# A change to a kernel

A Trainium2 kernel in raw Bass. Each change is traced through the code before it is run; then its result is given, and at the end why.

## The kernel

This version passes the check below.

~~~python
import concourse.bass as bass
from concourse import mybir
from contextlib import ExitStack
FP32 = mybir.dt.float32
FP32R = mybir.dt.float32r
INT32 = mybir.dt.int32
ALU = mybir.AluOpType
ACT = mybir.ActivationFunctionType
P = 128
B = 512
D = 128
F = 27
FP = 32
NCTX = 16
NPAIR = F * (F - 1) // 2
H1, H2 = 512, 256
J1, J2 = H1 // P, H2 // P
CH = B // P
NS = 4
NQ = P // NS
GB = 2
GF = 4
N_PICK = 8
IDS_PARTS = [(0, 1), (1, 3), (3, N_PICK)]
RING = 15
SPLITS = 3
ROW_CHUNKS = 3
ACT_HOT = 2
KT = 4
REPEATED = range(3, 6)
SLOTS = [
    (9, range(0, 8, 2), range(19, 23)),
    (10, range(7, 11), range(23, 27)),
    (19, range(12, 20, 2), range(0, 4)),
    (16, range(11, 19, 2), range(6, 10))]
ROWS = [F + len(REPEATED)] * 3 + [F]
FR = ROWS[0]
M_GRAM = 32 * (NS - 1) + FR
def position(row):
    return row if row < F else REPEATED[row - F]
def pair_places():
    places = {}
    for g, (split, left, right) in enumerate(SLOTS):
        for t in range(KT):
            for row in range(ROWS[g]):
                m, n = position(row), (left if row < split else right)[t]
                if m != n:
                    places.setdefault((min(m, n), max(m, n)), (32 * g + row, t))
    assert len(places) == NPAIR
    return places
PAIR_AT = pair_places()
CTX_ROWS = 32 - ROWS[3]
CTX_AT = [(row, min(CTX_ROWS, NCTX - row), 96 + ROWS[3], row // CTX_ROWS) for row in range(0, NCTX, CTX_ROWS)]
def plan_features(rows):
    order = sorted(range(F), key=lambda f: (rows[f], f))
    return sorted(order[:N_PICK]) + sorted(order[N_PICK:])
GATHER_POS = range(N_PICK, F)
GROUPS = [range(a, min(a + GF, F)) for a in range(N_PICK, F, GF)]
GRAMS_OF_CHUNK = 4
STEP_Q = NQ // GRAMS_OF_CHUNK
BANK_Q = STEP_Q // GB
BANK_COLS = BANK_Q * NS * F
assert BANK_COLS <= 512
def turns(chunk, first=0, end=len(GROUPS)):
    return [("turn", chunk, k) for k in range(first, end)]
def grams(chunk, first=0, end=GRAMS_OF_CHUNK):
    return [("gram", chunk * GRAMS_OF_CHUNK + i) for i in range(first, end)]
def layer(n, chunk):
    return [(f"layer{n}", chunk)]
def weave(*runs):
    return [step for run in runs for step in run]
def picks(first, end):
    return [("pick", i) for i in range(first, end)]
STEPS = weave(
    picks(0, 4), turns(0, 0, 1), picks(4, 5), turns(0, 1, 2), picks(5, 6), turns(0, 2, 3), picks(6, 7), turns(0, 3, 4),
    picks(7, N_PICK), turns(0, 4),
    grams(0, 0, 2), turns(1, 0, 1), grams(0, 2, 3), turns(1, 1, 3), grams(0, 3, 4), turns(1, 3),
    grams(1, 0, 2), turns(2, 0, 1), grams(1, 2, 3), layer(1, 0), turns(2, 1, 2), grams(1, 3), layer(2, 0), turns(2, 2, 3),
    layer(3, 0), layer(1, 1), turns(2, 3, 4), layer(2, 1), turns(2, 4), layer(3, 1),
    grams(2, 0, 2), turns(3, 0, 1), grams(2, 2, 3), turns(3, 1, 2), grams(2, 3), turns(3, 2, 3),
    layer(1, 2), turns(3, 3, 4), layer(2, 2), layer(3, 2), turns(3, 4),
    grams(3), layer(1, 3), layer(2, 3), layer(3, 3))
FILLS = [s for s in STEPS if s[0] in ("pick", "turn")]
def on_act(step):
    return step[0] == "pick" or step[2] % 2 == 1
def evicted(step):
    return sum(1 for s in FILLS[:FILLS.index(step) + 1] if on_act(s) == on_act(step))
def turned_at(step):
    return sum(1 for s in FILLS[:FILLS.index(step) + 1] if s[0] == "turn")
def build(nc, ids, ids_t, tables, feature, ctx_t, w1, b1, w2, b2, w3, out):
    with ExitStack() as stack:
        def sbuf(name, shape, dt=FP32):
            return stack.enter_context(nc.sbuf_tensor(name, shape, dt))
        def psum(name, shape):
            return stack.enter_context(nc.psum_tensor(name, shape, FP32))
        def sem(name):
            return stack.enter_context(nc.semaphore(name))
        picked = [tables[feature[pos]] for pos in range(N_PICK)]
        blocks = [-(-t.shape[0] // P) for t in picked]
        parts = [t.shape[0] // b for t, b in zip(picked, blocks)]
        assert all(p * b == t.shape[0] for p, b, t in zip(parts, blocks, picked))
        first_block = [sum(blocks[:i]) for i in range(N_PICK + 1)]
        max_blocks = max(blocks)
        spread = P - 16
        idx = sbuf("idx", [P, CH, F], INT32)
        ids_all = sbuf("ids_all", [P, N_PICK, B], INT32)
        row_of = {b: sbuf(f"row_of_{b}", [P, b]) for b in sorted(set(blocks))}
        minus_row = {b: sbuf(f"minus_row_{b}", [P, b]) for b in sorted(set(blocks))}
        table = sbuf("table", [P, 2, max_blocks, D])
        table_hi = sbuf("table_hi", [P, SPLITS, max_blocks, D], FP32R)
        table_lo = sbuf("table_lo", [P, SPLITS, max_blocks, D], FP32R)
        hot = sbuf("hot", [P, RING, B], FP32R)
        distance = sbuf("distance", [P, ACT_HOT, B])
        ident = sbuf("ident", [P, P])
        rows = sbuf("rows", [P, ROW_CHUNKS, len(GATHER_POS), D])
        emb = sbuf("emb", [P, CH, NQ, NS, FP])
        z = sbuf("z", [P, KT, B])
        w1s = sbuf("w1s", [P, KT, H1])
        w2s = sbuf("w2s", [P, J1, H2])
        w3s = sbuf("w3s", [P, J2])
        b1s = sbuf("b1s", [P, J1])
        b2s = sbuf("b2s", [P, J2])
        h1 = sbuf("h1", [P, 2, J1, P])
        h2 = sbuf("h2", [P, 2, J2, P])
        y = sbuf("y", [1, B])
        turn_bank = [psum(f"turn_bank_{i}", [P, GF, P]) for i in range(2)]
        gram = psum("gram", [P, 2 * GB, 512])
        hidden = [psum(f"hidden_{i}", [P, 4, P]) for i in range(2)]
        ids_in = sem("ids_in")
        ids_all_in = [sem(f"ids_all_in_{part}") for part in range(len(IDS_PARTS))]
        table_in = [sem(f"table_in_{i}") for i in range(2)]
        gathered = [[sem(f"gathered_{c}_{k}") for k in range(len(GROUPS))] for c in range(CH)]
        rows_numbered = sem("rows_numbered")
        rows_negated = sem("rows_negated")
        ident_zeroed = sem("ident_zeroed")
        ident_made = sem("ident_made")
        emb_zeroed = sem("emb_zeroed")
        repeated = sem("repeated")
        z_zeroed = sem("z_zeroed")
        z_based = [sem(f"z_based_{e}") for e in ("dve", "act")]
        hi_written = sem("hi_written")
        lo_written = sem("lo_written")
        hot_dve = sem("hot_dve")
        hot_act = sem("hot_act")
        distance_written = sem("distance_written")
        hot_used = sem("hot_used")
        weights_in = sem("weights_in")
        turned = sem("turned")
        emb_act = sem("emb_act")
        emb_dve = sem("emb_dve")
        gram_done = sem("gram_done")
        z_dve = sem("z_dve")
        z_act = sem("z_act")
        l1_done = sem("l1_done")
        h1_written = sem("h1_written")
        l2_done = sem("l2_done")
        h2_written = sem("h2_written")
        l3_done = sem("l3_done")
        y_written = sem("y_written")
        out_stored = sem("out_stored")
        n_weight_dmas = 5 + len(CTX_AT)
        block = stack.enter_context(nc.Block())
        def ids_part(i):
            return next(k for k, (a, e) in enumerate(IDS_PARTS) if a <= i < e)
        def act_blocks(i):
            return range(blocks[i] - ACT_HOT, blocks[i])
        def hot_slot(i, k):
            return (first_block[i] + k) % RING
        def evict_turn(engine, copy, step):
            _, c, k = step
            group = GROUPS[k]
            engine.wait_ge(turned, turned_at(step))
            return copy(emb[:, c, :, :, group[0]:group[-1] + 1],
                        turn_bank[FILLS.index(step) % 2][:, 0:len(group), :].rearrange("p f (s q) -> p q s f", s=NS))
        def evict_gram(engine, copy, based, i, quadrants):
            c, part = divmod(i, GRAMS_OF_CHUNK)
            bank, col = (i % 2) * GB, c * P + part * STEP_Q
            def move(s, g, rows, columns):
                src = gram[32 * s:32 * s + rows, bank:bank + GB, 0:BANK_COLS].rearrange(
                    "p k (q s n) -> p k q s n", q=BANK_Q, s=NS)[:, :, :, s, columns[0]:columns[-1] + 1:columns.step]
                dst = z[32 * g:32 * g + rows, :, col + s * NQ:col + s * NQ + STEP_Q]
                return copy(dst.rearrange("p t (k q) -> p k q t", k=GB), src)
            for s in quadrants:
                for g, (_, _, right) in enumerate(SLOTS):
                    last = move(s, g, ROWS[g], right)
            last.then_inc(based, 1)
            engine.wait_ge(based, i + 1)
            for s in quadrants:
                for g, (split, left, _) in enumerate(SLOTS):
                    last = move(s, g, split, left)
            return last
        @block.sync
        def _(sp):
            def load_table(i):
                if i >= 2:
                    sp.wait_ge(lo_written, i - 1)
                view = picked[i].rearrange("(p b) d -> p b d", b=blocks[i])
                for a, e in ((0, spread), (spread, parts[i])):
                    sp.dma_start(table[a:e, i % 2, 0:blocks[i], :], view[a:e, :, :]).then_inc(table_in[i % 2], 16)
            def load_ids(part):
                a, e = IDS_PARTS[part]
                sp.dma_start(ids_all[:, a:e, :].rearrange("p i b -> p (i b)"),
                             ids_t[0:1, a * B:e * B].to_broadcast([P, (e - a) * B])).then_inc(ids_all_in[part], 16)
            sp.dma_start(idx[:, :, :], ids.rearrange("(c p) f -> p c f", p=P)).then_inc(ids_in, 16)
            load_ids(0)
            load_table(0)
            load_ids(1)
            load_table(1)
            load_ids(2)
            for i in range(2, N_PICK):
                load_table(i)
            sp.dma_start(w1s[:, :, :], w1).then_inc(weights_in, 16)
            sp.dma_start(w2s[:, :, :], w2.rearrange("(t p) n -> p t n", p=P)).then_inc(weights_in, 16)
            sp.dma_start(w3s[:, :], w3).then_inc(weights_in, 16)
            sp.dma_start(b1s[:, :], b1).then_inc(weights_in, 16)
            sp.dma_start(b2s[:, :], b2).then_inc(weights_in, 16)
            sp.wait_ge(z_zeroed, 1)
            for row, k, part, t in CTX_AT:
                sp.dma_start(z[part:part + k, t, :], ctx_t[row:row + k, :]).then_inc(weights_in, 16)
            sp.wait_ge(y_written, CH)
            sp.dma_start(out, y[:, :]).then_inc(out_stored, 16)
            sp.wait_ge(out_stored, 16)
        @block.gpsimd
        def _(pool):
            for b in row_of:
                nc.gpsimd.iota(row_of[b][:, :], pattern=[[1, b]], base=0, channel_multiplier=b,
                               allow_small_or_imprecise_dtypes=True).then_inc(rows_numbered, 1)
            nc.gpsimd.memset(ident[:, :], 0.0).then_inc(ident_zeroed, 1)
            pool.wait_ge(ident_zeroed, 1)
            nc.gpsimd.affine_select(out=ident[:, :], in_=ident[:, :], compare_op=ALU.not_equal, fill=1.0,
                                    base=0, pattern=[[-1, P]], channel_multiplier=1).then_inc(ident_made, 1)
            nc.gpsimd.memset(z[:, :, :], 0.0).then_inc(z_zeroed, 1)
            pool.wait_ge(ids_in, 16)
            for c in range(CH):
                for k, group in enumerate(GROUPS):
                    if c >= ROW_CHUNKS:
                        pool.wait_ge(turned, turned_at(("turn", c - ROW_CHUNKS, k)))
                    for pos in group:
                        f = feature[pos]
                        pool.indirect_dma_start(
                            out=rows[:, c % ROW_CHUNKS, pos - N_PICK, :], out_offset=None, in_=tables[f][:, :],
                            in_offset=bass.IndirectOffsetOnAxis(ap=idx[:, c, f:f + 1], axis=0),
                        ).then_inc(gathered[c][k], 16)
        @block.vector
        def _(dve):
            def make_hot(i):
                dve.wait_ge(ids_all_in[ids_part(i)], 16)
                n = parts[i]
                for k in range(blocks[i]):
                    if k in act_blocks(i):
                        continue
                    if first_block[i] + k >= RING:
                        dve.wait_ge(hot_used, first_block[i] + k - RING + 1)
                    nc.vector.tensor_scalar(hot[0:n, hot_slot(i, k), :], ids_all[0:n, i, :],
                                            row_of[blocks[i]][0:n, k:k + 1], None, ALU.is_equal).then_inc(hot_dve, 1)
            def split_low(i):
                n = parts[i]
                dve.wait_ge(hi_written, i + 1)
                if i >= SPLITS:
                    dve.wait_ge(hot_used, first_block[i - SPLITS + 1])
                nc.vector.tensor_tensor(table_lo[0:n, i % SPLITS, 0:blocks[i], :], table[0:n, i % 2, 0:blocks[i], :],
                                        table_hi[0:n, i % SPLITS, 0:blocks[i], :].bitcast(FP32),
                                        ALU.subtract).then_inc(lo_written, 1)
            def repeat(c):
                if c == 0:
                    dve.wait_ge(emb_act, evicted(("pick", REPEATED[-1])))
                nc.vector.tensor_copy(emb[:, c, :, :, F:FR],
                                      emb[:, c, :, :, REPEATED[0]:REPEATED[-1] + 1]).then_inc(repeated, 1)
            nc.vector.memset(emb[:, :, :, :, FR:FP].rearrange("p c q s f -> p (c q s) f"), 0.0).then_inc(emb_zeroed, 1)
            dve.wait_ge(rows_numbered, len(row_of))
            make_hot(0)
            split_low(0)
            split_low(1)
            for step in STEPS:
                if step[0] == "pick":
                    i = step[1]
                    if i + 1 < N_PICK:
                        make_hot(i + 1)
                    if i + 2 < N_PICK:
                        split_low(i + 2)
                    if i == N_PICK - 1:
                        repeat(0)
                elif step[0] == "turn" and not on_act(step):
                    evict_turn(dve, nc.vector.tensor_copy, step).then_inc(emb_dve, 1)
                elif step[0] == "gram":
                    if step[1] == 0:
                        dve.wait_ge(z_zeroed, 1)
                    dve.wait_ge(gram_done, step[1] + 1)
                    evict_gram(dve, nc.vector.tensor_copy, z_based[0], step[1], (0, 1)).then_inc(z_dve, 1)
                    c, part = divmod(step[1], GRAMS_OF_CHUNK)
                    if part == 0 and c + 1 < CH:
                        repeat(c + 1)
        @block.scalar
        def _(act):
            def split_high(i):
                n = parts[i]
                act.wait_ge(table_in[i % 2], 32 * (i // 2 + 1))
                if i >= SPLITS:
                    act.wait_ge(hot_used, first_block[i - SPLITS + 1])
                nc.scalar.copy(table_hi[0:n, i % SPLITS, 0:blocks[i], :], table[0:n, i % 2, 0:blocks[i], :]).then_inc(
                    hi_written, 1)
            def make_hot(i):
                n = parts[i]
                act.wait_ge(ids_all_in[ids_part(i)], 16)
                for d, k in enumerate(act_blocks(i)):
                    if i >= 1:
                        act.wait_ge(hot_act, ACT_HOT * (i - 1) + d + 1)
                    nc.scalar.activation(distance[0:n, d, :], ids_all[0:n, i, :], ACT.Abs,
                                         bias=minus_row[blocks[i]][0:n, k:k + 1]).then_inc(distance_written, 1)
                for d, k in enumerate(act_blocks(i)):
                    if first_block[i] + k >= RING:
                        act.wait_ge(hot_used, first_block[i] + k - RING + 1)
                    act.wait_ge(distance_written, ACT_HOT * i + d + 1)
                    nc.scalar.activation(hot[0:n, hot_slot(i, k), :], distance[0:n, d, :], ACT.Relu,
                                         bias=1.0, scale=-1.0).then_inc(hot_act, 1)
            act.wait_ge(rows_numbered, len(row_of))
            for b in row_of:
                nc.scalar.mul(minus_row[b][:, :], row_of[b][:, :], -1.0).then_inc(rows_negated, 1)
            split_high(0)
            act.wait_ge(rows_negated, len(row_of))
            make_hot(0)
            split_high(1)
            for step in STEPS:
                if step[0] == "pick":
                    i = step[1]
                    fill = FILLS.index(step)
                    if i + 1 < N_PICK:
                        make_hot(i + 1)
                    act.wait_ge(hot_used, first_block[i + 1])
                    nc.scalar.copy(
                        emb[:, :, :, :, i],
                        turn_bank[fill % 2][:, :, :].rearrange("p c (s q) -> p c q s", s=NS)).then_inc(emb_act, 1)
                    if i + 2 < N_PICK:
                        split_high(i + 2)
                elif step[0] == "turn" and on_act(step):
                    evict_turn(act, nc.scalar.copy, step).then_inc(emb_act, 1)
                elif step[0] == "gram":
                    if step[1] == 0:
                        act.wait_ge(z_zeroed, 1)
                    act.wait_ge(gram_done, step[1] + 1)
                    evict_gram(act, nc.scalar.copy, z_based[1], step[1], (2, 3)).then_inc(z_act, 1)
                elif step[0] == "layer1":
                    c = step[1]
                    if c == 0:
                        act.wait_ge(weights_in, 16 * n_weight_dmas)
                    for j in range(J1):
                        if j % 2 == 0:
                            act.wait_ge(l1_done, 2 * c + j // 2 + 1)
                        last = nc.scalar.activation(h1[:, c % 2, j, :], hidden[j // 2][:, j % 2, :], ACT.Relu,
                                                    bias=b1s[:, j:j + 1])
                    last.then_inc(h1_written, 1)
                elif step[0] == "layer2":
                    c = step[1]
                    for j in range(J2):
                        act.wait_ge(l2_done, 2 * c + j + 1)
                        last = nc.scalar.activation(h2[:, c % 2, j, :], hidden[j][:, 2, :], ACT.Relu,
                                                    bias=b2s[:, j:j + 1])
                    last.then_inc(h2_written, 1)
                elif step[0] == "layer3":
                    c = step[1]
                    act.wait_ge(l3_done, c + 1)
                    nc.scalar.copy(y[:, c * P:(c + 1) * P], hidden[0][0:1, 3, :]).then_inc(y_written, 1)
        @block.tensor
        def _(pe):
            def wait_bank(fill):
                if fill >= 2:
                    before = FILLS[fill - 2]
                    pe.wait_ge(emb_act if on_act(before) else emb_dve, evicted(before))
            pe.wait_ge(ident_made, 1)
            for step in STEPS:
                if step[0] == "pick":
                    i = step[1]
                    fill = FILLS.index(step)
                    wait_bank(fill)
                    pe.wait_ge(hi_written, i + 1)
                    n = parts[i]
                    bank = turn_bank[fill % 2][:, :, :].rearrange("p c s -> p (c s)")
                    dve_blocks = blocks[i] - ACT_HOT
                    for k in range(blocks[i]):
                        if k in act_blocks(i):
                            pe.wait_ge(hot_act, ACT_HOT * i + k - dve_blocks + 1)
                        else:
                            pe.wait_ge(hot_dve, first_block[i] - ACT_HOT * i + k + 1)
                        nc.tensor.matmul(bank, table_hi[0:n, i % SPLITS, k, :], hot[0:n, hot_slot(i, k), :],
                                         start=(k == 0), stop=False)
                    pe.wait_ge(lo_written, i + 1)
                    for k in range(blocks[i]):
                        last = nc.tensor.matmul(bank, table_lo[0:n, i % SPLITS, k, :], hot[0:n, hot_slot(i, k), :],
                                                start=False, stop=(k == blocks[i] - 1))
                        last.then_inc(hot_used, 1)
                elif step[0] == "turn":
                    _, c, k = step
                    group = GROUPS[k]
                    fill = FILLS.index(step)
                    wait_bank(fill)
                    pe.wait_ge(gathered[c][k], 16 * len(group))
                    for pos in group:
                        last = nc.tensor.transpose(turn_bank[fill % 2][:, pos - group[0], :],
                                                   rows[:, c % ROW_CHUNKS, pos - N_PICK, :], ident[:, :])
                    last.then_inc(turned, 1)
                elif step[0] == "gram":
                    i = step[1]
                    c, part = divmod(i, GRAMS_OF_CHUNK)
                    if i == 0:
                        pe.wait_ge(emb_zeroed, 1)
                    if i >= 2:
                        pe.wait_ge(z_dve, i - 1)
                        pe.wait_ge(z_act, i - 1)
                    if part == 0:
                        pe.wait_ge(repeated, c + 1)
                        own = [s for s in FILLS if s[0] == "pick" or s[1] == c]
                        pe.wait_ge(emb_act, max(evicted(s) for s in own if on_act(s)))
                        pe.wait_ge(emb_dve, max(evicted(s) for s in own if not on_act(s)))
                    for k in range(GB):
                        for qq in range(BANK_Q):
                            q = part * STEP_Q + k * BANK_Q + qq
                            last = nc.tensor.matmul(
                                gram[0:M_GRAM, (i % 2) * GB + k, qq * NS * F:(qq + 1) * NS * F],
                                emb[:, c, q, :, :].rearrange("p s f -> p (s f)")[:, 0:M_GRAM],
                                emb[:, c, q, :, 0:F], start=True, stop=True)
                    last.then_inc(gram_done, 1)
                elif step[0] == "layer1":
                    c = step[1]
                    cols = slice(c * P, (c + 1) * P)
                    if c == 0:
                        pe.wait_ge(weights_in, 16 * n_weight_dmas)
                    else:
                        pe.wait_ge(y_written, c)
                    pe.wait_ge(z_dve, GRAMS_OF_CHUNK * (c + 1))
                    pe.wait_ge(z_act, GRAMS_OF_CHUNK * (c + 1))
                    for j in range(J1):
                        for t in range(KT):
                            last = nc.tensor.matmul(hidden[j // 2][:, j % 2, :], w1s[:, t, j * P:(j + 1) * P],
                                                    z[:, t, cols], start=(t == 0), stop=(t == KT - 1))
                        if j % 2 == 1:
                            last.then_inc(l1_done, 1)
                elif step[0] == "layer2":
                    c = step[1]
                    pe.wait_ge(h1_written, c + 1)
                    for j in range(J2):
                        for t in range(J1):
                            last = nc.tensor.matmul(hidden[j][:, 2, :], w2s[:, t, j * P:(j + 1) * P],
                                                    h1[:, c % 2, t, :], start=(t == 0), stop=(t == J1 - 1))
                        last.then_inc(l2_done, 1)
                elif step[0] == "layer3":
                    c = step[1]
                    pe.wait_ge(h2_written, c + 1)
                    for t in range(J2):
                        last = nc.tensor.matmul(hidden[0][0:1, 3, :], w3s[:, t:t + 1],
                                                h2[:, c % 2, t, :], start=(t == 0), stop=(t == J2 - 1))
                    last.then_inc(l3_done, 1)
def kernel(**inputs):
    import numpy as _np
    import concourse.bacc as _bacc
    from concourse import mybir as _mybir
    from concourse.bass_utils import run_bass_kernel_spmd as _run
    nc = _bacc.Bacc("TRN2", target_bir_lowering=False, num_devices=1)
    arrays = {}
    def dram(name, a):
        a = _np.ascontiguousarray(a)
        arrays[f"in_{name}_dram"] = a
        return nc.dram_tensor(f"in_{name}_dram", a.shape, _mybir.dt.from_np(a.dtype), kind="ExternalInput").ap()
    ids = dram("ids", inputs["ids"])
    tables = [dram(f"tbl_{f}", inputs[f"tbl_{f}"]) for f in range(F)]
    feature = plan_features([t.shape[0] for t in tables])
    ids_t = dram("ids_t", _np.asarray(inputs["ids"]).T[[feature[pos] for pos in range(N_PICK)]].reshape(1, N_PICK * B))
    ctx_t = dram("ctx_t", _np.asarray(inputs["dense_ctx"]).T)
    w_top1 = _np.asarray(inputs["W_top1"])
    w1_rows = _np.zeros((P, KT, H1), w_top1.dtype)
    first_pair = [f * (F - 1) - f * (f - 1) // 2 - f - 1 for f in range(F)]
    for (m, n), (part, t) in PAIR_AT.items():
        a, b = sorted((feature[m], feature[n]))
        w1_rows[part, t] = w_top1[first_pair[a] + b]
    for row, k, part, t in CTX_AT:
        w1_rows[part:part + k, t] = w_top1[NPAIR + row:NPAIR + row + k]
    w1 = dram("W_top1", w1_rows)
    b1 = dram("b_top1", _np.asarray(inputs["b_top1"]).reshape(J1, P).T)
    w2 = dram("W_top2", inputs["W_top2"])
    b2 = dram("b_top2", _np.asarray(inputs["b_top2"]).reshape(J2, P).T)
    w3 = dram("W_top3", _np.asarray(inputs["W_top3"]).reshape(J2, P).T)
    out = nc.dram_tensor("out_0_dram", (1, B), FP32, kind="ExternalOutput").ap()
    build(nc, ids, ids_t, tables, feature, ctx_t, w1, b1, w2, b2, w3, out)
    r = _run(nc, [arrays], core_ids=[0])
    return _np.asarray(r.results[0]["out_0_dram"]).reshape(B, 1)
~~~

## The check

Each version is built for the chip and then run in the instruction-level simulator with its race detector on. The run must end, and the outputs must be finite and agree with the reference within bounds. A version can fail by a data race, a semaphore race, a deadlock, NaN or inf, wrong values, a read of memory that it has not written, or a refusal by the build. The simulator fills memory that was never written with NaN and refuses most reads of bytes that still belong to an earlier tile.

## Change 1, to the kernel above

~~~diff
--- before.py
+++ after.py
@@ -21,10 +21,12 @@
 GB = 2
 GF = 4
 N_PICK = 8
-IDS_PARTS = [(0, 1), (1, 3), (3, N_PICK)]
+IDS_PARTS = [(0, 1), (1, 2), (2, 3), (3, 5), (5, N_PICK)]
+TABLES = 3
 RING = 15
 SPLITS = 3
 ROW_CHUNKS = 3
+LEAD = 2
 ACT_HOT = 2
 KT = 4
 REPEATED = range(3, 6)
@@ -36,6 +38,8 @@
 ROWS = [F + len(REPEATED)] * 3 + [F]
 FR = ROWS[0]
 M_GRAM = 32 * (NS - 1) + FR
+ALL_MOVES = [(s, g) for s in range(NS) for g in range(len(SLOTS))]
+DVE_MOVES, ACT_MOVES = ALL_MOVES[:7], ALL_MOVES[7:]
 def position(row):
     return row if row < F else REPEATED[row - F]
 def pair_places():
@@ -81,6 +85,9 @@
     layer(1, 2), turns(3, 3, 4), layer(2, 2), layer(3, 2), turns(3, 4),
     grams(3), layer(1, 3), layer(2, 3), layer(3, 3))
 FILLS = [s for s in STEPS if s[0] in ("pick", "turn")]
+EARLY = sum(1 for s in STEPS[:STEPS.index(("gram", 0))] if s in FILLS)
+def bank_number(fill):
+    return fill % 4 if fill < EARLY else fill % 2
 def on_act(step):
     return step[0] == "pick" or step[2] % 2 == 1
 def evicted(step):
@@ -106,7 +113,7 @@
         ids_all = sbuf("ids_all", [P, N_PICK, B], INT32)
         row_of = {b: sbuf(f"row_of_{b}", [P, b]) for b in sorted(set(blocks))}
         minus_row = {b: sbuf(f"minus_row_{b}", [P, b]) for b in sorted(set(blocks))}
-        table = sbuf("table", [P, 2, max_blocks, D])
+        table = sbuf("table", [P, TABLES, max_blocks, D])
         table_hi = sbuf("table_hi", [P, SPLITS, max_blocks, D], FP32R)
         table_lo = sbuf("table_lo", [P, SPLITS, max_blocks, D], FP32R)
         hot = sbuf("hot", [P, RING, B], FP32R)
@@ -126,9 +133,11 @@
         turn_bank = [psum(f"turn_bank_{i}", [P, GF, P]) for i in range(2)]
         gram = psum("gram", [P, 2 * GB, 512])
         hidden = [psum(f"hidden_{i}", [P, 4, P]) for i in range(2)]
+        def bank_of(fill):
+            return (turn_bank + hidden)[bank_number(fill)]
         ids_in = sem("ids_in")
         ids_all_in = [sem(f"ids_all_in_{part}") for part in range(len(IDS_PARTS))]
-        table_in = [sem(f"table_in_{i}") for i in range(2)]
+        table_in = [sem(f"table_in_{i}") for i in range(TABLES)]
         gathered = [[sem(f"gathered_{c}_{k}") for k in range(len(GROUPS))] for c in range(CH)]
         rows_numbered = sem("rows_numbered")
         rows_negated = sem("rows_negated")
@@ -171,8 +180,8 @@
             group = GROUPS[k]
             engine.wait_ge(turned, turned_at(step))
             return copy(emb[:, c, :, :, group[0]:group[-1] + 1],
-                        turn_bank[FILLS.index(step) % 2][:, 0:len(group), :].rearrange("p f (s q) -> p q s f", s=NS))
-        def evict_gram(engine, copy, based, i, quadrants):
+                        bank_of(FILLS.index(step))[:, 0:len(group), :].rearrange("p f (s q) -> p q s f", s=NS))
+        def evict_gram(engine, copy, based, i, places):
             c, part = divmod(i, GRAMS_OF_CHUNK)
             bank, col = (i % 2) * GB, c * P + part * STEP_Q
             def move(s, g, rows, columns):
@@ -180,34 +189,29 @@
                     "p k (q s n) -> p k q s n", q=BANK_Q, s=NS)[:, :, :, s, columns[0]:columns[-1] + 1:columns.step]
                 dst = z[32 * g:32 * g + rows, :, col + s * NQ:col + s * NQ + STEP_Q]
                 return copy(dst.rearrange("p t (k q) -> p k q t", k=GB), src)
-            for s in quadrants:
-                for g, (_, _, right) in enumerate(SLOTS):
-                    last = move(s, g, ROWS[g], right)
+            for s, g in places:
+                last = move(s, g, ROWS[g], SLOTS[g][2])
             last.then_inc(based, 1)
             engine.wait_ge(based, i + 1)
-            for s in quadrants:
-                for g, (split, left, _) in enumerate(SLOTS):
-                    last = move(s, g, split, left)
+            for s, g in places:
+                last = move(s, g, SLOTS[g][0], SLOTS[g][1])
             return last
         @block.sync
         def _(sp):
             def load_table(i):
-                if i >= 2:
-                    sp.wait_ge(lo_written, i - 1)
+                if i >= TABLES:
+                    sp.wait_ge(lo_written, i - TABLES + 1)
                 view = picked[i].rearrange("(p b) d -> p b d", b=blocks[i])
                 for a, e in ((0, spread), (spread, parts[i])):
-                    sp.dma_start(table[a:e, i % 2, 0:blocks[i], :], view[a:e, :, :]).then_inc(table_in[i % 2], 16)
+                    sp.dma_start(table[a:e, i % TABLES, 0:blocks[i], :], view[a:e, :, :]).then_inc(table_in[i % TABLES], 16)
             def load_ids(part):
                 a, e = IDS_PARTS[part]
                 sp.dma_start(ids_all[:, a:e, :].rearrange("p i b -> p (i b)"),
                              ids_t[0:1, a * B:e * B].to_broadcast([P, (e - a) * B])).then_inc(ids_all_in[part], 16)
             sp.dma_start(idx[:, :, :], ids.rearrange("(c p) f -> p c f", p=P)).then_inc(ids_in, 16)
-            load_ids(0)
-            load_table(0)
-            load_ids(1)
-            load_table(1)
-            load_ids(2)
-            for i in range(2, N_PICK):
+            for i in range(N_PICK):
+                if i < len(IDS_PARTS):
+                    load_ids(i)
                 load_table(i)
             sp.dma_start(w1s[:, :, :], w1).then_inc(weights_in, 16)
             sp.dma_start(w2s[:, :, :], w2.rearrange("(t p) n -> p t n", p=P)).then_inc(weights_in, 16)
@@ -229,7 +233,6 @@
             pool.wait_ge(ident_zeroed, 1)
             nc.gpsimd.affine_select(out=ident[:, :], in_=ident[:, :], compare_op=ALU.not_equal, fill=1.0,
                                     base=0, pattern=[[-1, P]], channel_multiplier=1).then_inc(ident_made, 1)
-            nc.gpsimd.memset(z[:, :, :], 0.0).then_inc(z_zeroed, 1)
             pool.wait_ge(ids_in, 16)
             for c in range(CH):
                 for k, group in enumerate(GROUPS):
@@ -258,7 +261,7 @@
                 dve.wait_ge(hi_written, i + 1)
                 if i >= SPLITS:
                     dve.wait_ge(hot_used, first_block[i - SPLITS + 1])
-                nc.vector.tensor_tensor(table_lo[0:n, i % SPLITS, 0:blocks[i], :], table[0:n, i % 2, 0:blocks[i], :],
+                nc.vector.tensor_tensor(table_lo[0:n, i % SPLITS, 0:blocks[i], :], table[0:n, i % TABLES, 0:blocks[i], :],
                                         table_hi[0:n, i % SPLITS, 0:blocks[i], :].bitcast(FP32),
                                         ALU.subtract).then_inc(lo_written, 1)
             def repeat(c):
@@ -267,17 +270,17 @@
                 nc.vector.tensor_copy(emb[:, c, :, :, F:FR],
                                       emb[:, c, :, :, REPEATED[0]:REPEATED[-1] + 1]).then_inc(repeated, 1)
             nc.vector.memset(emb[:, :, :, :, FR:FP].rearrange("p c q s f -> p (c q s) f"), 0.0).then_inc(emb_zeroed, 1)
+            nc.vector.memset(z[:, :, :], 0.0).then_inc(z_zeroed, 1)
             dve.wait_ge(rows_numbered, len(row_of))
-            make_hot(0)
-            split_low(0)
-            split_low(1)
+            for i in range(LEAD):
+                make_hot(i)
+                split_low(i)
             for step in STEPS:
                 if step[0] == "pick":
                     i = step[1]
-                    if i + 1 < N_PICK:
-                        make_hot(i + 1)
-                    if i + 2 < N_PICK:
-                        split_low(i + 2)
+                    if i + LEAD < N_PICK:
+                        make_hot(i + LEAD)
+                        split_low(i + LEAD)
                     if i == N_PICK - 1:
                         repeat(0)
                 elif step[0] == "turn" and not on_act(step):
@@ -286,7 +289,7 @@
                     if step[1] == 0:
                         dve.wait_ge(z_zeroed, 1)
                     dve.wait_ge(gram_done, step[1] + 1)
-                    evict_gram(dve, nc.vector.tensor_copy, z_based[0], step[1], (0, 1)).then_inc(z_dve, 1)
+                    evict_gram(dve, nc.vector.tensor_copy, z_based[0], step[1], DVE_MOVES).then_inc(z_dve, 1)
                     c, part = divmod(step[1], GRAMS_OF_CHUNK)
                     if part == 0 and c + 1 < CH:
                         repeat(c + 1)
@@ -294,12 +297,12 @@
         def _(act):
             def split_high(i):
                 n = parts[i]
-                act.wait_ge(table_in[i % 2], 32 * (i // 2 + 1))
+                act.wait_ge(table_in[i % TABLES], 32 * (i // TABLES + 1))
                 if i >= SPLITS:
                     act.wait_ge(hot_used, first_block[i - SPLITS + 1])
-                nc.scalar.copy(table_hi[0:n, i % SPLITS, 0:blocks[i], :], table[0:n, i % 2, 0:blocks[i], :]).then_inc(
+                nc.scalar.copy(table_hi[0:n, i % SPLITS, 0:blocks[i], :], table[0:n, i % TABLES, 0:blocks[i], :]).then_inc(
                     hi_written, 1)
-            def make_hot(i):
+            def measure(i):
                 n = parts[i]
                 act.wait_ge(ids_all_in[ids_part(i)], 16)
                 for d, k in enumerate(act_blocks(i)):
@@ -307,6 +310,8 @@
                         act.wait_ge(hot_act, ACT_HOT * (i - 1) + d + 1)
                     nc.scalar.activation(distance[0:n, d, :], ids_all[0:n, i, :], ACT.Abs,
                                          bias=minus_row[blocks[i]][0:n, k:k + 1]).then_inc(distance_written, 1)
+            def make_hot(i):
+                n = parts[i]
                 for d, k in enumerate(act_blocks(i)):
                     if first_block[i] + k >= RING:
                         act.wait_ge(hot_used, first_block[i] + k - RING + 1)
@@ -316,29 +321,35 @@
             act.wait_ge(rows_numbered, len(row_of))
             for b in row_of:
                 nc.scalar.mul(minus_row[b][:, :], row_of[b][:, :], -1.0).then_inc(rows_negated, 1)
+            act.wait_ge(rows_negated, len(row_of))
+            measure(0)
             split_high(0)
-            act.wait_ge(rows_negated, len(row_of))
             make_hot(0)
-            split_high(1)
+            for i in range(1, LEAD):
+                split_high(i)
+                measure(i)
+                make_hot(i)
+            split_high(LEAD)
             for step in STEPS:
                 if step[0] == "pick":
                     i = step[1]
                     fill = FILLS.index(step)
-                    if i + 1 < N_PICK:
-                        make_hot(i + 1)
                     act.wait_ge(hot_used, first_block[i + 1])
                     nc.scalar.copy(
                         emb[:, :, :, :, i],
-                        turn_bank[fill % 2][:, :, :].rearrange("p c (s q) -> p c q s", s=NS)).then_inc(emb_act, 1)
-                    if i + 2 < N_PICK:
-                        split_high(i + 2)
+                        bank_of(fill)[:, :, :].rearrange("p c (s q) -> p c q s", s=NS)).then_inc(emb_act, 1)
+                    if i + LEAD < N_PICK:
+                        measure(i + LEAD)
+                        make_hot(i + LEAD)
+                    if i + LEAD + 1 < N_PICK:
+                        split_high(i + LEAD + 1)
                 elif step[0] == "turn" and on_act(step):
                     evict_turn(act, nc.scalar.copy, step).then_inc(emb_act, 1)
                 elif step[0] == "gram":
                     if step[1] == 0:
                         act.wait_ge(z_zeroed, 1)
                     act.wait_ge(gram_done, step[1] + 1)
-                    evict_gram(act, nc.scalar.copy, z_based[1], step[1], (2, 3)).then_inc(z_act, 1)
+                    evict_gram(act, nc.scalar.copy, z_based[1], step[1], ACT_MOVES).then_inc(z_act, 1)
                 elif step[0] == "layer1":
                     c = step[1]
                     if c == 0:
@@ -363,8 +374,9 @@
         @block.tensor
         def _(pe):
             def wait_bank(fill):
-                if fill >= 2:
-                    before = FILLS[fill - 2]
+                others = [f for f in range(fill) if bank_number(f) == bank_number(fill)]
+                if others:
+                    before = FILLS[others[-1]]
                     pe.wait_ge(emb_act if on_act(before) else emb_dve, evicted(before))
             pe.wait_ge(ident_made, 1)
             for step in STEPS:
@@ -374,7 +386,7 @@
                     wait_bank(fill)
                     pe.wait_ge(hi_written, i + 1)
                     n = parts[i]
-                    bank = turn_bank[fill % 2][:, :, :].rearrange("p c s -> p (c s)")
+                    bank = bank_of(fill)[:, :, :].rearrange("p c s -> p (c s)")
                     dve_blocks = blocks[i] - ACT_HOT
                     for k in range(blocks[i]):
                         if k in act_blocks(i):
@@ -395,7 +407,7 @@
                     wait_bank(fill)
                     pe.wait_ge(gathered[c][k], 16 * len(group))
                     for pos in group:
-                        last = nc.tensor.transpose(turn_bank[fill % 2][:, pos - group[0], :],
+                        last = nc.tensor.transpose(bank_of(fill)[:, pos - group[0], :],
                                                    rows[:, c % ROW_CHUNKS, pos - N_PICK, :], ident[:, :])
                     last.then_inc(turned, 1)
                 elif step[0] == "gram":
~~~

### Trace

1. The hunks, in order.
 - Constants: `IDS_PARTS` grows to five parts; `TABLES = 3` and `LEAD = 2` are new.
 - `ALL_MOVES[:7]` and `ALL_MOVES[7:]` divide 16 gram moves.
 - `EARLY`, `bank_number` and `bank_of` put early fills on four PSUM banks, `hidden` included.
 - `table` and `table_in` go from 2 slots to 3.
 - `evict_turn` reads `bank_of`; `evict_gram` takes (s, g) places.
 - SP: the `lo_written` threshold and the load order change.
 - Pool loses the `z` memset; DVE gains it.
 - DVE and ACT run two tables ahead. ACT's `make_hot` splits into `measure` and `make_hot`.
 - PE: `wait_bank` looks up the last fill in the same bank; pick and turn outputs use `bank_of`.

2. Table slots. Could load 3 overwrite slot 0 while it is still read? `sp.wait_ge(lo_written, i - TABLES + 1)` gives 1 for i=3, so `split_low(0)` is complete, and it waited `hi_written >= 1`. For i=7 the threshold is 5, so table 4 (slot 1) is finished. ACT waits `32 * (i // TABLES + 1)`: 32 for tables 0 to 2, 64 for 3 to 5, 96 for 6 and 7. Each load makes two increments of 16. The next load on a semaphore starts only after the earlier one was consumed, so no count is filled by a later DMA.

3. Ids parts. `ids_part` gives 0, 1, 2, 3, 3, 4, 4, 4. SP issues `load_ids(4)` after `load_table(3)`, which needs `lo_written >= 1`; that comes from DVE's prelude and needs part 0, table 0, Pool's iotas and ACT's `split_high(0)`. Every part has its own semaphore with one DMA. No cycle.

4. Prelude and lead. ACT does measure 0, high 0, hot 0, high 1, measure 1, hot 1, high 2. `measure(1)` waits `hot_act >= 1` and `>= 2`, both from `make_hot(0)`. DVE does hot 0, low 0, hot 1, low 1. At pick 0 DVE makes hot 2 and low 2; `hi_written >= 3` comes from `split_high(2)` in the prelude. At pick 3 DVE needs `hi_written >= 6`, from `split_high(5)`, which ACT issues after evicting pick 2. It waits `hot_used >= first_block[3]`, already met there, and table 5, whose load needs `lo_written >= 3`, issued at DVE's pick 0. The last lead work is at pick 5 (table 7).

5. Can the hot ring deadlock? ACT's largest wait at pick i is `first_block[i+3] - RING`. Even above `first_block[i+1]`, PE can run pick i+1, whose hot and high slices ACT has already issued. DVE's largest wait at pick i is `first_block[i+3] - 17`. It passes `first_block[i+2]` only for a table of more than 17 blocks, which the SBUF sum of step 9 excludes. Turns in between wait on fills four back, and those evictions precede. Slot reuse waits for `hot_used`, incremented by the low matmul, the last reader. Closed.

6. `table_hi` and `table_lo` keep three slots. `split_high(i+3)` waits `hot_used >= first_block[i+1]`, so the matmuls of table i are over. The low ones waited `lo_written >= i+1`, so DVE's read of that high slot is over too. `split_low(3)` waits `hot_used >= first_block[1]`. Closed.

7. Banks for fills. Before gram 0 there are 8 picks and 5 turns: `EARLY` = 13. Fills 0 to 12 use banks 0,1,2,3,... and end on 0. Fill 4 waits for fill 0. Fill 13 takes bank 1; its last user is fill 9. Fill 14 takes bank 0; its last user is fill 12. The last `hidden` users are fills 10 and 11. Could layer 1 of chunk 0 overwrite them unread? Gram 0 on PE waits for `emb_act` and `emb_dve` over all picks and chunk 0 turns, which includes both, and PE reaches layer 1 later. `start=(t == 0)` opens each layer group afresh. Shapes are both `[P, 4, P]`, one 2 KiB bank. Closed.

8. The `z` memset. The only increment of `z_zeroed` is now DVE's, value 1. SP waits before the context DMAs, DVE and ACT before gram 0's moves, and PE reads `z` after `z_dve` and `z_act`. The DVE queue meets its own wait after the memset, so it does not block. `z` is written in full before its first read.

9. Space, in bytes per partition: everything besides the three table buffers is about 175,500, and the three take 4608 per block of the largest table. Under about 208 KiB, that allows 8 blocks. The growth is 512 per block. The table sizes are not printed, so the total cannot be completed.

10. The gram split. `ALL_MOVES` runs s outer, g inner. DVE gets (0,0) to (0,3), (1,0), (1,1), (1,2); ACT gets (1,3) and all of s=2 and s=3. Do the destinations overlap? (1,3) writes `z[96:123]`; DVE's s=1 moves write partitions 0 to 93 in the same columns. Disjoint. Both passes of one place stay on one engine, with `engine.wait_ge(based, i + 1)` between them.

11. The sources of these moves: `src = gram[32 * s:32 * s + rows, bank:bank + GB, ...]`. With s=1, DVE reads partitions 32 to 61 and ACT reads partitions 32 to 58, both in banks `(i % 2) * GB` and the next. Is there an order? DVE waits `gram_done >= i+1`; ACT waits the same value. `z_based` is one semaphore per engine, and each engine waits only on its own. `z_dve` and `z_act` are waited on by PE alone. Nothing orders ACT's (1,3) against DVE's (1,0) to (1,2), in either pass.

12. Does reading against reading matter? The bytes are not changed, so an ordinary data race does not arise. The Trainium skill's PSUM page says that two different engines on one bank × 32-partition quadrant at once raise `PSUM_COLLISION`, ScalarE-read with VectorE-read included, disjoint columns included, and that colliding readers mostly get wrong data. Different quadrants of one bank are clean. The old split, (0, 1) to DVE and (2, 3) to ACT, kept the engines in separate quadrants; the new one shares quadrant 1 in all 16 grams. ACT's first right move is (1,3) while DVE is on s=0, so overlap depends on timing, but drift and the second pass leave it unordered.

13. Other PSUM pairs: PE's gram i writes the pair opposite to gram i-1 and waits for `z_dve` and `z_act` of i-2. Turn banks have one reader each, ordered by `emb_act` or `emb_dve`. Those close.

14. Weighing: slots, leads, counters and reused banks close. The one fault is the unordered DVE and ACT access to quadrant 1 of the gram banks, first met at gram 0. It is a bank conflict by the chip's rule; whether the check counts two reads as one is not settled by the printed lines. The forecast is a bank conflict, with a pass a serious alternative.

Verdict before the run: it fails with a data race (chance of passing: 45 in 100).

### Result

The version failed with a data race.

~~~text
PsumBankConflict: PSUM bank conflict (core 0): Activation READ(gram) and the earlier DVE READ(gram) both use PSUM bank 2, partitions 32-63, and nothing orders them: the earlier instruction is DVE instruction #69 and engine Activation is only synchronized with DVE instructions through #62.
Prior Instruction I-468 : DVE TensorCopy out=[dt.float32@z_set+131104:[[2048, 30], [1, 8], [512, 4]]] in=[dt.float32@gram_set+65563:[[2048, 30], [512, 2], [108, 4], [1, 4]]]  update:S[z_based_dve]++1
Current Instruction I-869 : ACT TensorCopy wait:S[gram_done]>=1 out=[dt.float32@z_set+196640:[[2048, 27], [1, 8], [512, 4]]] in=[dt.float32@gram_set+65569:[[2048, 27], [512, 2], [108, 4], [1, 4]]] 
~~~

## Trying a fix

Steps 10 to 12 found it. DVE #69 is I-468, right move (1,2); I-869 is ACT's right move (1,3). Both read bank 2, partitions 32-63, and ACT knows DVE only through #62. ACT's (1,3) needs a `z_dve` wait, placed last to keep the seven-to-nine split.

~~~diff
--- before.py
+++ after.py
@@ -40,5 +40,5 @@
 M_GRAM = 32 * (NS - 1) + FR
 ALL_MOVES = [(s, g) for s in range(NS) for g in range(len(SLOTS))]
-DVE_MOVES, ACT_MOVES = ALL_MOVES[:7], ALL_MOVES[7:]
+DVE_MOVES, ACT_MOVES = [ALL_MOVES[:7]], [ALL_MOVES[8:], ALL_MOVES[7:8]]
 def position(row):
     return row if row < F else REPEATED[row - F]
@@ -182,5 +182,5 @@
             return copy(emb[:, c, :, :, group[0]:group[-1] + 1],
                         bank_of(FILLS.index(step))[:, 0:len(group), :].rearrange("p f (s q) -> p q s f", s=NS))
-        def evict_gram(engine, copy, based, i, places):
+        def evict_gram(engine, copy, based, i, batches):
             c, part = divmod(i, GRAMS_OF_CHUNK)
             bank, col = (i % 2) * GB, c * P + part * STEP_Q
@@ -190,10 +190,13 @@
                 dst = z[32 * g:32 * g + rows, :, col + s * NQ:col + s * NQ + STEP_Q]
                 return copy(dst.rearrange("p t (k q) -> p k q t", k=GB), src)
-            for s, g in places:
-                last = move(s, g, ROWS[g], SLOTS[g][2])
-            last.then_inc(based, 1)
-            engine.wait_ge(based, i + 1)
-            for s, g in places:
-                last = move(s, g, SLOTS[g][0], SLOTS[g][1])
+            for b, places in enumerate(batches):
+                if b > 0:
+                    engine.wait_ge(z_dve, i + 1)
+                for s, g in places:
+                    last = move(s, g, ROWS[g], SLOTS[g][2])
+                last.then_inc(based, 1)
+                engine.wait_ge(based, len(batches) * i + b + 1)
+                for s, g in places:
+                    last = move(s, g, SLOTS[g][0], SLOTS[g][1])
             return last
         @block.sync
~~~

ACT now reads quadrant 1 only after `z_dve >= i + 1`, when both DVE passes of gram i are over. DVE reuses that bank pair only after PE has waited for `z_act`. ACT's own counter becomes 2i+1 and 2i+2; DVE's stays i+1. DVE's gram i needs nothing from ACT's gram i, so the wait closes no cycle. A later fault hidden by this first conflict is the main remaining risk, and a small one. Chance of passing: 90 in 100.

The patched version passed the check.

The pass confirms that ordering ACT's (1,3) moves after DVE's moves of the same gram removes the conflict in the simulator; the patched version was not run on a chip. The patch cures the fault and keeps the seven-to-nine split. It gives up the overlap of ACT's (1,3) moves with DVE's moves of the same gram, and adds one wait on `z_dve` per gram and a second increment of, and wait on, ACT's own counter. The other hunks were not tested alone.

## Why change 1 failed

The code and the Trainium skill's PSUM page decide this: two engines on one bank and 32-partition quadrant must be ordered, even when both only read. In the passing kernel `for s in quadrants`, with (0, 1) for DVE and (2, 3) for ACT, kept the engines in different quadrants.

A chip would be harmed when the reads overlap. How often they overlap in this kernel is not measured.

The trace in hindsight. The forecast was right, by the right cause. Steps 11 and 12 decided it. Step 13 is false where it says "Turn banks have one reader each". Each fill has one reader, but bank 0 is read by ACT for fill 0 (pick 0) and by DVE for fill 4 (turn 0 of chunk 0), ordered through `wait_bank` on PE.

The result settles the doubt left in step 14: the check does count two reads as a conflict. Step 9 could not complete its space sum, since the table sizes are not printed. The build reached simulation, so space was no obstacle. The trace named no second fault, and the pass of the patched version showed none.

To carry over. When PSUM evacuation is redivided between VectorE and ScalarE, list the bank and 32-partition quadrant of every source on each side. If one quadrant of one bank falls to both engines, look for a wait that orders them, even if both only read.
